# A change to a kernel

A Trainium2 kernel in raw Bass. Each change is traced through the code before it is run; then its result is given, and at the end why.

## The inputs

From the reference program:

~~~python
kernel_name = 'mk_seq_postln_d1_jaxref_r4_944a29'
_drawn_inputs = setup_inputs
def setup_inputs(seed: int=0):
    np.random.seed(seed)
    _w = jnp.asarray
    def _L0_attn_setup():
        import jax, jax.numpy as jnp
        import numpy as np
        BATCH, SEQ, D_MODEL, N_HEADS, D_HEAD = (2, 512, 512, 16, 128)
        ATTN_SCALE = np.sqrt(D_HEAD).astype(np.float32)
        IGNORE = jnp.float32(-100000.0)
        key = jax.random.key(seed)
        ks = jax.random.split(key, 5)
        init = 1.0 / np.sqrt(D_MODEL)
        return {'x': jax.random.normal(ks[0], (BATCH, SEQ, D_MODEL), jnp.float32), 'W_Q': jax.random.normal(ks[1], (N_HEADS, D_MODEL, D_HEAD), jnp.float32) * init, 'W_K': jax.random.normal(ks[2], (N_HEADS, D_MODEL, D_HEAD), jnp.float32) * init, 'W_V': jax.random.normal(ks[3], (N_HEADS, D_MODEL, D_HEAD), jnp.float32) * init, 'W_O': jax.random.normal(ks[4], (N_HEADS, D_HEAD, D_MODEL), jnp.float32) * init, 'b_Q': jnp.zeros((N_HEADS, D_HEAD), jnp.float32), 'b_K': jnp.zeros((N_HEADS, D_HEAD), jnp.float32), 'b_V': jnp.zeros((N_HEADS, D_HEAD), jnp.float32), 'b_O': jnp.zeros((D_MODEL,), jnp.float32)}
    _L0_attn_in = _L0_attn_setup()
    def _L0_ffn_setup():
        import jax, jax.numpy as jnp
        import numpy as np
        D_MODEL = 512
        D_FF = 2048
        def absmean_quant(w):
            scale = jnp.mean(jnp.abs(w))
            mask = (jnp.abs(w) >= scale * 0.7).astype(w.dtype)
            return jnp.sign(w) * mask
        key = jax.random.key(seed)
        k_x, k_w1, k_w2 = jax.random.split(key, 3)
        x = jax.random.normal(k_x, (4, 1024, D_MODEL), dtype=jnp.float32)
        w1 = jax.random.normal(k_w1, (D_FF, D_MODEL), dtype=jnp.float32)
        b1 = jnp.zeros((D_FF,), dtype=jnp.float32)
        w2 = jax.random.normal(k_w2, (D_MODEL, D_FF), dtype=jnp.float32)
        b2 = jnp.zeros((D_MODEL,), dtype=jnp.float32)
        return {'x': x, 'w1': w1, 'b1': b1, 'w2': w2, 'b2': b2}
    _L0_ffn_in = _L0_ffn_setup()
    _d = {'L0_attn_x': _L0_attn_in['x'], 'L0_attn_W_Q': _L0_attn_in['W_Q'], 'L0_attn_W_K': _L0_attn_in['W_K'], 'L0_attn_W_V': _L0_attn_in['W_V'], 'L0_attn_W_O': _L0_attn_in['W_O'], 'L0_attn_b_Q': _L0_attn_in['b_Q'], 'L0_attn_b_K': _L0_attn_in['b_K'], 'L0_attn_b_V': _L0_attn_in['b_V'], 'L0_attn_b_O': _L0_attn_in['b_O'], 'L0_ffn_w1': _L0_ffn_in['w1'], 'L0_ffn_b1': _L0_ffn_in['b1'], 'L0_ffn_w2': _L0_ffn_in['w2'], 'L0_ffn_b2': _L0_ffn_in['b2']}
    _x0 = _d['L0_attn_x']
    _d['L0_attn_x'] = jax.random.normal(jax.random.fold_in(jax.random.key(seed), 1), (1, 2048, 512), dtype=_x0.dtype)
    del _x0
    return _d
def setup_inputs(seed=0):
    import zlib
    import numpy as np
    out = dict(_drawn_inputs(seed))
    spreads = {'L0_attn_b_Q': (0.0, 0.552),
     'L0_attn_b_K': (0.0, 0.8),
     'L0_attn_b_V': (0.0, 0.1),
     'L0_attn_b_O': (0.0, 0.1),
     'L0_ffn_b1': (0.0, 0.8),
     'L0_ffn_b2': (0.0, 0.8)}
    factors = {}
    for name, (base, spread) in spreads.items():
        noise = np.random.default_rng([zlib.crc32(name.encode()), seed]).standard_normal(out[name].shape)
        drawn = base * np.exp(spread * noise) if base else spread * noise
        out[name] = jnp.asarray(drawn.astype(out[name].dtype))
    for name, factor in factors.items():
        out[name] = (out[name] * factor).astype(out[name].dtype)
    return out
~~~

## The kernel

This version passes the check below. Parts that the changes do not touch are left out, as marked.

~~~python
from contextlib import ExitStack
import concourse.bass as bass
from concourse import mybir
F32 = mybir.dt.float32
F32R = mybir.dt.float32r
BF16 = mybir.dt.bfloat16
ALU = mybir.AluOpType
ACT = mybir.ActivationFunctionType
AX_X = mybir.AxisListType.X
P = 128
BANK = 512
EPS = 1e-5
MASKED = -1.0e5
GROUPS = 4
RING = 3
SRING = 4
PTRING = 4
UNITS = 60
HI_UNITS = 56
KTS = 40
EVENTS = 40
CARRY_U = 17
CARRY_K = 16
def event(g, j, b):
    return sum(4 * (n + 1) for n in range(g)) + j * (g + 1) + b
# ... lines 26 to 84 left out
def hi_index(order):
    units = [it[3] if it[0] == "kt" else it[2] for it in order if it[0] in ("q", "k", "vt", "v", "kt")]
    return {u: n for n, u in enumerate(units)}
class Map:
    ZONES = {"x": 64, "w": 18, "even": 24, "k": 16, "v": 16, "odd": 32, "pt": 16, "q": 16, "own": 5}
    def __init__(self, nc):
        self.nc, self.next = nc, {}
        at = -(-nc.sbuf_base // 64) * 64
        for zone, kib in self.ZONES.items():
            self.next[zone] = at
            at += kib * 1024
        self.start = dict(self.next)
        assert at <= nc.sbuf_usable_end
    def stage(self):
        self.next = {z: self.next[z] if z == "own" else a for z, a in self.start.items()}
    def put(self, zone, name, shape, dt=F32):
        size = 2 if dt == BF16 else 4
        for n in shape[1:]:
            size *= n
        t = self.nc.alloc_sbuf_tensor_at(name, shape, dt, offset=self.next[zone])
        self.next[zone] += -(-size // 32) * 32
        return t
def attention_stage(nc, sem, sbuf, banks, ident, H, T, DM, DH, xT, wq, wk, wv, bqkv, f1, f2, abs_sums, z_dram, rinv_dram):
    C = DM // P
    SCALE = float(DH) ** -0.5
    NEG = MASKED / SCALE
    assert DH == P and T == GROUPS * BANK and C == 4
    sb = sbuf.put
    x_hi = sb("x", "x_hi", [P, C, T], F32R)
    x_lo = sb("x", "x_lo", [P, C, T], F32R)
# ... lines 115 to 120 left out
    vt = sb("q", "vt", [P, BANK])
    probs_even = sb("even", "probs_even", [P, GROUPS, 3 * BANK])
    probs_odd = sb("odd", "probs_odd", [P, GROUPS, 4 * BANK])
# ... lines 124 to 127 left out
    w_raw = sb("w", "w_raw", [P, 3, C, DH])
    w_hi = sb("w", "w_hi", [P, 3, C, DH], F32R)
    w_lo = sb("w", "w_lo", [P, 3, C, DH], F32R)
    b_raw = sb("own", "b_raw", [P, 4])
# ... lines 132 to 141 left out
    rinv = sb("own", "rinv", [P, GROUPS])
    probs = [probs_even, probs_odd]
    score, ring, z_ps = banks[0:SRING], banks[SRING:SRING + RING], banks[SRING + RING]
    x_loaded = [sem(f"x_loaded{g}") for g in range(GROUPS)]
    x_hi_ready = sem("x_hi_ready")
    x_lo_ready = sem("x_lo_ready")
    first_w_loaded = sem("first_w_loaded")
    w_loaded = sem("w_loaded")
    w_part = sem("w_part")
    w_ready = sem("w_ready")
    consts = sem("consts")
    ring_full = sem("ring_full")
    ring_hi = sem("ring_hi")
    ring_lo = sem("ring_lo")
# ... lines 156 to 160 left out
    rinv_ready = sem("rinv_ready")
    rinv_saved = sem("rinv_saved")
    rinv_spread = sem("rinv_spread")
    z_stored = [sem(f"z_stored{n}") for n in range(2)]
    f_loaded = sem("f_loaded")
    f_summed = sem("f_summed")
    def load_weights(eng, h, loaded):
        for n, w in enumerate((wq, wk, wv)):
            eng.dma_start(w_raw[:, n, :, :], w[h, :, :].rearrange("(c p) e -> p c e", p=P)
                          ).then_inc(loaded, 16)
        eng.dma_start(b_raw[:, 0:3], bqkv[h, :, :]).then_inc(loaded, 16)
    def count(eng, s, per_head, h, n):
        if isinstance(h, int):
            if h * per_head + n > 0:
                eng.wait_ge(s, h * per_head + n)
        else:
            assert per_head + n > 0
            eng.wait_ge(s, h * per_head + n)
    def bank(first, u):
        return (u if first else u - CARRY_U) % RING
    def slot(first, m):
        return (m if first else m - CARRY_K) % PTRING
    def for_heads(eng, run):
        run(0, head_order(True), True)
        with eng.Fori(1, H) as h:
            run(h, head_order(False), False)
        run(H, tail_order(), False)
    LAST_VT = [it[2] for it in head_order(False) if it[0] == "vt"][-1] - CARRY_U
    last_vt = (H - 1) * UNITS + LAST_VT + 1
    def sync(sp, before_norm, before_tail):
        for g in range(GROUPS):
            blk = slice(g * BANK, (g + 1) * BANK)
            if g == 1:
                sp.wait_ge(first_w_loaded, 64)
            sp.dma_start(probs_odd[:, :, blk], xT.rearrange("(c p) t -> p c t", p=P)[:, :, blk]
                         ).then_inc(x_loaded[g], 16)
        f1_v, f2_v = (f.rearrange("(n p) d -> n p d", p=P) for f in (f1, f2))
        def load_ffn_slices(h):
            for n, f in enumerate((f1_v, f2_v)):
                count(sp, f_summed, 2, h, 0)
                sp.dma_start(f_raw[:, n, :], f[h, :, :]).then_inc(f_loaded, 16)
        def run(h, order, first):
            for it in order:
                if it[0] == "sum":
                    _, gp, carried = it
                    n = gp + 1 - (GROUPS if carried else 0)
                    count(sp, rinv_ready, GROUPS, h, n)
                    sp.dma_start(rinv_dram.rearrange("(p j) -> p j", p=P), rinv[:]).then_inc(rinv_saved, 16)
                    count(sp, rinv_saved, 16 * GROUPS, h, 16 * n)
                    sp.dma_start(rinv_all[:], rinv_dram.rearrange("(a q) -> a q", a=1).to_broadcast([P, BANK])
                                 ).then_inc(rinv_spread, 16)
                if it[0] == "norm":
                    _, gp, u, n = it
                    hz = h - 1 if gp == GROUPS - 1 else h
                    count(sp, ring_lo, UNITS, h, u + 1 - (0 if first else CARRY_U))
                    slot_z = gp % 2
                    sp.dma_start(z_dram[gp, :, :, hz, :].rearrange("i e q -> e i q"),
                                 z_out[:, slot_z, :].rearrange("e (i q) -> e i q", q=P)
                                 ).then_inc(z_stored[slot_z], 16)
        def run_last(h, order, first):
            run(h, order[:-1], first)
            sp.wait_ge(ring_lo, last_vt)
            before_norm(sp)
            run(h, order[-1:], first)
# ... lines 225 to 234 left out
    def gpsimd(pool):
# ... lines 236 to 241 left out
            pool.affine_select(out=m[:], in_=m[:], compare_op=ALU.not_equal, fill=1.0, base=0,
                               pattern=[[-1, P]], channel_multiplier=1).then_inc(consts, 1)
        pool.affine_select(out=mask_bf[:], in_=mask_bf[:], compare_op=ALU.is_ge, fill=NEG, base=0,
                           pattern=[[-1, P]], channel_multiplier=1).then_inc(consts, 1)
        def split(h):
            if isinstance(h, int):
                pool.wait_ge(first_w_loaded, 64)
            else:
                pool.wait_ge(w_loaded, h * 64)
            pool.tensor_tensor(b_cur[:, 0:3], b_raw[:, 0:3], zeros[:, 0:3], ALU.add).then_inc(w_part, 1)
            for n in range(3):
                pool.tensor_scalar(w_hi[:, n, :, :], w_raw[:, n, :, :], 1.0, 0.0, ALU.mult, ALU.add
                                   ).then_inc(w_part, 1)
                pool.wait_ge(w_part, h * 6 + (2 * n + 2))
                last = pool.tensor_tensor(w_lo[:, n, :, :], w_raw[:, n, :, :],
                                          w_hi[:, n, :, :].bitcast(F32), ALU.subtract)
                last.then_inc(w_part if n < 2 else w_ready, 1)
        split(0)
        with pool.Fori(1, H) as h:
            pool.wait_ge(w_part, h * 6)
            pool.wait_ge(w_ready, h)
            load_weights(pool, h, w_loaded)
            pool.wait_ge(ring_lo, (h - 1) * UNITS + (LAST_VT + 1))
            split(h)
    def scalar(act):
        def hi_part(out, src, bias=None):
            if bias is None:
                return nc.scalar.activation(out, src, ACT.Copy)
            return nc.scalar.activation(out, src, ACT.Identity, bias=bias)
        load_weights(act, 0, first_w_loaded)
        def x_part(g):
            blk = slice(g * BANK, (g + 1) * BANK)
            act.wait_ge(x_loaded[g], 16)
            hi_part(x_hi[:, :, blk], probs_odd[:, :, blk]).then_inc(x_hi_ready, 1)
        x_part(0)
        x_part(1)
        def run(h, order, first):
            off = 0 if first else CARRY_U
            for it in order:
                kind, g = it[0], it[1]
                if kind in ("q", "k", "vt", "v"):
                    u = it[2]
                    src = ring[bank(first, u)]
                    count(act, ring_full, UNITS, h, u + 1 - off)
                    if kind == "q":
                        i = hi_part(q_hi[:], src[:], b_cur[:, 0:1])
                    elif kind == "k":
                        i = hi_part(k_hi[:, g * BANK:(g + 1) * BANK], src[:], b_cur[:, 1:2])
                    elif kind == "vt":
                        i = hi_part(vt[:, 0:BANK // 2], src[:, 0:BANK // 2], b_cur[:, 2:3])
                    else:
                        i = hi_part(v_hi[:, g * BANK:(g + 1) * BANK], src[:])
                    i.then_inc(ring_hi, 1)
                    if first and kind == "v" and g == 0:
                        x_part(2)
                        x_part(3)
                elif kind == "kt":
                    _, _, kt, u, m, _ = it
                    c0 = max(0, kt - 4 * g) * P
                    count(act, ring_full, UNITS, h, u + 1 - off)
                    hi_part(pt_hi[:, slot(first, m), c0:], ring[bank(first, u)][:, c0:]
                            ).then_inc(ring_hi, 1)
                elif kind == "exp":
                    _, _, j, b, e = it
                    w = P * (j + 1) if b == g else BANK
                    hh = 4 * g + j + 1 - (16 if e < 0 else 0)
                    count(act, max_ready, 4 * GROUPS, h, hh)
                    nc.scalar.activation(probs[g % 2][:, j, b * BANK:b * BANK + w],
                                         score[e % SRING][:, 0:w], ACT.Exp,
                                         bias=neg_max[:, g % 2, j:j + 1], scale=SCALE,
                                         accum_out=sums[:, g % 2, j, b:b + 1]).then_inc(exp_done, 1)
        for_heads(act, run)
    def vector(dve):
        def x_part(g):
            blk = slice(g * BANK, (g + 1) * BANK)
            dve.wait_ge(x_hi_ready, g + 1)
            dve.tensor_tensor(x_lo[:, :, blk], probs_odd[:, :, blk], x_hi[:, :, blk].bitcast(F32),
                              ALU.subtract).then_inc(x_lo_ready, 1)
        x_part(0)
        x_part(1)
        def run(h, order, first):
            off = 0 if first else CARRY_U
            hi_off = 0 if first else CARRY_K
            hi = hi_index(order)
            for it in order:
                kind, g = it[0], it[1]
                if kind in ("q", "k", "vt", "v"):
# ... lines 329 to 341 left out
                        i = dve.tensor_scalar(vt[:, BANK // 2:], src[:, BANK // 2:], b_cur[:, 2:3], None,
                                              ALU.add)
                    else:
                        i = dve.tensor_tensor(v_lo[:, blk], src[:], v_hi[:, blk].bitcast(F32),
                                              ALU.subtract)
                    i.then_inc(ring_lo, 1)
                    if first and kind == "v" and g == 0:
                        x_part(2)
                        x_part(3)
                elif kind == "kt":
                    _, _, kt, u, m, _ = it
                    c0 = max(0, kt - 4 * g) * P
                    s = slot(first, m)
                    count(dve, ring_hi, HI_UNITS, h, hi[u] + 1 - hi_off)
                    dve.tensor_tensor(pt_lo[:, s, c0:], ring[bank(first, u)][:, c0:],
                                      pt_hi[:, s, c0:].bitcast(F32), ALU.subtract).then_inc(ring_lo, 1)
                elif kind == "norm":
                    _, gp, u, n = it
# ... lines 360 to 364 left out
                    dve.tensor_tensor(z_out[:, gp % 2, :].rearrange("e (j p) -> e j p", p=P),
                                      z_ps[:].rearrange("e (j p) -> e j p", p=P),
                                      rinv_all[:].rearrange("e (p j) -> e j p", p=P), ALU.mult
                                      ).then_inc(ring_lo, 1)
                elif kind == "s":
                    _, _, j, b, e = it
# ... lines 371 to 391 left out
                        else abs_sums[:, n, h:h + 1]
                    dve.tensor_reduce(column, f_raw[:, n, :], AX_X, ALU.add,
                                      apply_absolute_value=True).then_inc(f_summed, 1)
        for_heads(dve, run)
    def tensor(pe, fill):
        pe.wait_ge(consts, 7)
        def project(out, n, g):
            blk = slice(g * BANK, (g + 1) * BANK)
            for c in range(C):
                nc.tensor.matmul(out, w_hi[:, n, c, :], x_hi[:, c, blk], start=(c == 0), stop=False)
                nc.tensor.matmul(out, w_hi[:, n, c, :], x_lo[:, c, blk], start=False, stop=False)
                last = nc.tensor.matmul(out, w_lo[:, n, c, :], x_hi[:, c, blk], start=False,
                                        stop=(c == C - 1))
            return last
        def run(h, order, first):
            off = 0 if first else CARRY_U
            for it in order:
                kind, g = it[0], it[1]
                if kind in ("q", "k", "vt", "v"):
                    u = it[2]
                    out = ring[bank(first, u)]
                    if first and g == 0 and kind != "vt" and kind != "v":
                        pe.wait_ge(w_part, 3 if kind == "q" else 5)
                    if kind == ("vt" if first else "q") and g == 0:
                        pe.wait_ge(w_ready, h + 1)
                    if kind == "q" and first:
                        pe.wait_ge(x_lo_ready, g + 1)
                    count(pe, ring_lo, UNITS, h, u - RING + 1 - off)
                    if kind == "v":
                        u_vt = [x[2] for x in order if x[0] == "vt" and x[1] == g][0]
                        count(pe, ring_lo, UNITS, h, u_vt + 1 - off)
                        for t in range(GROUPS):
                            last = nc.tensor.transpose(out[:, t * P:(t + 1) * P],
                                                       vt[:, t * P:(t + 1) * P], ident[:])
                    else:
                        last = project(out[:], ("q", "k", "vt").index(kind), g)
                    last.then_inc(ring_full, 1)
                elif kind == "kt":
                    _, _, kt, u, m, carried = it
                    count(pe, ring_lo, UNITS, h, u - RING + 1 - off)
                    count(pe, exp_done, EVENTS, h, event(g, 3, kt // 4) + 1 + carried)
                    for j in range(max(0, kt - 4 * g), GROUPS):
                        last = nc.tensor.transpose(ring[bank(first, u)][:, j * P:(j + 1) * P],
                                                   probs[g % 2][:, j, kt * P:(kt + 1) * P], ident[:])
                    last.then_inc(ring_full, 1)
                elif kind == "fill":
                    fill(pe)
                elif kind == "pv":
# ... lines 440 to 448 left out
                    if end:
                        last.then_inc(ring_full, 1)
                elif kind == "s":
                    _, _, j, b, e = it
# ... lines 453 to 463 left out
                    if b == g:
                        last = nc.tensor.matmul(out[:, w - P:w], ident_bf[:], mask_bf[:], start=False,
                                                stop=True)
                    last.then_inc(score_full, 1)
        for_heads(pe, run)
    return dict(
# ... lines 470 to 473 left out
def post_norm(nc, dve, var, r0, t1, t2, rstd, chain, base, root, root_ready, turn):
    dve.wait_ge(root_ready, turn)
    dve.reciprocal(r0, root).then_inc(chain, 1)
    dve.wait_ge(chain, base + 1)
    dve.tensor_tensor(t1, r0, r0, ALU.mult).then_inc(chain, 1)
    dve.wait_ge(chain, base + 2)
    dve.tensor_tensor(t2, t1, var, ALU.mult).then_inc(chain, 1)
    dve.wait_ge(chain, base + 3)
    dve.tensor_scalar(t1, t2, -0.5, 1.5, ALU.mult, ALU.add).then_inc(chain, 1)
    dve.wait_ge(chain, base + 4)
    dve.tensor_tensor(rstd, t1, r0, ALU.mult).then_inc(chain, 1)
    dve.wait_ge(chain, base + 5)
def projection_stage(nc, sem, sbuf, banks, before, H, T, DM, F, x, wo, bo, w1T, w2T, abs_sums, w1_t, w2_t, z_dram,
                     x1_dram):
    TILES = T // P
    PAIRS = TILES // 2
    HALF = F * (DM // P) // PAIRS
    WO_PARTS = 8
    HP = H // WO_PARTS
    FILL = H // 4
# ... lines 494 to 497 left out
    zt_raw = sb("w", "zt_raw", [P, H, P])
    zt_hi = [None, None]
    zt_lo = [None, None]
    zt_hi[0] = sb("even", "zt_hi0", [P, H, P], F32R)
    zt_lo[0] = sb("even", "zt_lo0", [P, H, P], F32R)
    zt_hi[1] = sb("even", "zt_hi1", [P, H, P], F32R)
    zt_lo[1] = sb("k", "zt_lo1", [P, H, P], F32R)
# ... lines 505 to 526 left out
    z_loaded = sem("z_loaded")
    z_hi_ready = sem("z_hi_ready")
    z_lo_ready = sem("z_lo_ready")
# ... lines 530 to 553 left out
    w2_flat = w2_t[:].rearrange("p c d -> p (c d)")
    def after(eng, s, value, least):
        if least > 0:
            eng.wait_ge(s, value)
    def for_pairs(eng, pair, before_last=None):
        pair(0, 0)
        with eng.Fori(1, PAIRS - 1) as it:
            pair(it, 1)
        pair(PAIRS - 1, PAIRS - 1, before_last)
    def load_z(sp, i, least):
        after(sp, z_lo_ready, i, least)
        sp.dma_start(zt_raw[:], z_dram.rearrange("g i e h q -> (g i) e h q")[i, :, :, :]
                     ).then_inc(z_loaded, 16)
    def first_loads(sp):
        for n in range(WO_PARTS):
            if n >= 2:
                sp.wait_ge(wo_lo_ready, n - 1)
            sp.dma_start(wo_raw[:, n % 2, :, :], wo_v[:, n * HP:(n + 1) * HP, :]
                         ).then_inc(wo_loaded[n % 2], 16)
            if n == 1:
                sp.wait_ge(*before["group_stored"](0))
                load_z(sp, 0, 0)
    def second_loads(sp):
        sp.dma_start(bo_all[:], bo.rearrange("(a d) -> a d", a=1).to_broadcast([P, DM])
                     ).then_inc(bo_loaded, 16)
        load_z(sp, 1, 1)
    def sync(sp, before_last):
        sp.wait_ge(before["ring_lo"], before["all_heads_units"])
        sp.wait_ge(before["f_summed"], 2 * H)
        def pair(it, least, before_last=None):
            for p in range(2):
                if p == 1 and before_last:
                    before_last()
                i = it * 2 + p
                if isinstance(it, int) and i == 1:
                    for s in before["z_stored"]:
                        sp.wait_ge(s, before["stores"])
                if not (isinstance(it, int) and i in (0, TILES - 1)):
                    load_z(sp, i + 1, 2 * least + p + 1)
                after(sp, xb_ready, i - 1, 2 * least + p - 1)
                sp.dma_start(x_t[:, p, :], x_v[i, :, :]).then_inc(x_loaded[p], 16)
                after(sp, ternary, i, 2 * least + p)
                if p == 0:
                    sp.dma_start(f_raw[:], w1T[it, :, :]).then_inc(f_loaded, 16)
                else:
                    sp.dma_start(f_raw[:].rearrange("p (a d) -> p a d", d=DM), w2_v[it, :, :, :]
                                 ).then_inc(f_loaded, 16)
        for_pairs(sp, pair, before_last)
    def gpsimd(pool):
        def split(hi, lo, raw, hi_ready, lo_ready, count):
            pool.tensor_scalar(hi, raw, 1.0, 0.0, ALU.mult, ALU.add).then_inc(hi_ready, 1)
            pool.wait_ge(hi_ready, count)
            pool.tensor_tensor(lo, raw, hi.bitcast(F32), ALU.subtract).then_inc(lo_ready, 1)
        pool.wait_ge(before["ring_lo"], before["last_vt"])
        for n in range(WO_PARTS):
            pool.wait_ge(wo_loaded[n % 2], 16 * (n // 2 + 1))
            hs = slice(n * HP, (n + 1) * HP)
            split(wo_hi[:, hs, :], wo_lo[:, hs, :], wo_raw[:, n % 2, :, :], wo_hi_ready, wo_lo_ready, n + 1)
        pool.wait_ge(before["ring_lo"], before["all_heads_units"])
        pool.wait_ge(z_loaded, 16)
        split(zt_hi[0][:], zt_lo[0][:], zt_raw[:], z_hi_ready, z_lo_ready, 1)
        pool.wait_ge(bo_loaded, 16)
        def pair(it, least, before_last=None):
            for p in range(2):
                if p == 1 and before_last:
                    before_last()
                i = it * 2 + p
                pool.wait_ge(x_loaded[p], it * 16 + 16)
                after(pool, r_ready, i - 1, 2 * least + p - 1)
                pool.tensor_tensor(xb_t[:, p, :], x_t[:, p, :], bo_all[:], ALU.add).then_inc(xb_ready, 1)
                pool.wait_ge(x1_ready, i + 1)
                pool.dma_start(x1_v[i, :, :], x1_t[:, p, :]).then_inc(x1_stored[p], 16)
        for_pairs(pool, pair)
    def root_of(act, i):
        act.wait_ge(var_ready, i + 1)
        nc.scalar.activation(root, var, ACT.Sqrt).then_inc(root_ready, 1)
    def scalar(act, before_last):
        def z_part(i, p):
            act.wait_ge(z_loaded, i * 16 + 16)
            nc.scalar.activation(zt_hi[p][:], zt_raw[:], ACT.Copy).then_inc(z_hi_ready, 1)
        def pair(it, least, before_last=None):
            for p in range(2):
                if p == 1 and before_last:
                    before_last()
                i = it * 2 + p
                if not (isinstance(it, int) and i == TILES - 1):
                    after(act, out_full, i, 2 * least + p)
                    z_part(i + 1, 1 - p)
                if not (isinstance(it, int) and i == TILES - 1):
                    root_of(act, i)
        for_pairs(act, pair, before_last)
    def finish(dve, it, p, least):
        i = it * 2 + p
        post_norm(nc, dve, var, r0, t1, t2, rstd, ln_chain, i * 5, root, root_ready, i + 1)
        after(dve, x1_stored[p], it * 16, least)
        dve.tensor_scalar(x1_t[:, p, :], r_t[:], mv[:, 0, 0:1], rstd, ALU.subtract, ALU.mult
                          ).then_inc(x1_ready, 1)
    def vector(dve, before_last):
        def z_part(i, p):
            dve.wait_ge(z_hi_ready, i + 1)
            dve.tensor_tensor(zt_lo[p][:], zt_raw[:], zt_hi[p][:].bitcast(F32), ALU.subtract
                              ).then_inc(z_lo_ready, 1)
        def thresholds():
            dve.wait_ge(total_ready, 1)
            dve.tensor_scalar(thr[:], sum_ps, 1.0 / (F * DM), 0.7, ALU.mult, ALU.mult).then_inc(scale_ready, 1)
            dve.wait_ge(scale_ready, 1)
            dve.tensor_scalar(neg_thr[:], thr[:], -1.0, None, ALU.mult).then_inc(thr_ready, 1)
            dve.wait_ge(thr_ready, 1)
        dve.memset(ones[:], 1.0).then_inc(ones_ready, 1)
        dve.tensor_reduce(sums[:], abs_sums[:], AX_X, ALU.add).then_inc(sums_ready, 1)
        def pair(it, least, before_last=None):
            for p in range(2):
                if p == 1 and before_last:
                    before_last()
                i = it * 2 + p
                if not (isinstance(it, int) and i == TILES - 1):
                    z_part(i + 1, 1 - p)
                if isinstance(it, int) and i == 0:
                    thresholds()
                dve.wait_ge(out_full, i + 1)
                dve.wait_ge(xb_ready, i + 1)
                after(dve, x1_ready, i, 2 * least + p)
                dve.tensor_tensor(r_t[:], out_ps[p][:], xb_t[:, p, :], ALU.add).then_inc(r_ready, 1)
                dve.wait_ge(r_ready, i + 1)
                dve.bn_stats(st[:], r_t[:]).then_inc(ln_step, 1)
                dve.wait_ge(f_loaded, i * 16 + 16)
                dve.tensor_scalar(below[:], f_raw[:], neg_thr[:, p:p + 1], None, ALU.is_le
                                  ).then_inc(below_ready, 1)
                dve.wait_ge(ln_step, i * 2 + 1)
                dve.wait_ge(below_ready, i + 1)
                flat = (w1_flat, w2_flat)[p]
                dve.scalar_tensor_tensor(out=flat[:, bass.ds(it * HALF, HALF)], in0=f_raw[:],
                                         scalar=thr[:, p:p + 1], in1=below[:], op0=ALU.is_ge,
                                         op1=ALU.subtract).then_inc(ternary, 1)
                dve.bn_aggr(mv[:, 0, :], st[:]).then_inc(ln_step, 1)
                dve.wait_ge(ln_step, i * 2 + 2)
                dve.tensor_scalar(var, mv[:, :, 1], EPS, None, ALU.add).then_inc(var_ready, 1)
                if not (isinstance(it, int) and i == TILES - 1):
                    finish(dve, it, p, least)
        for_pairs(dve, pair, before_last)
    def tile_heads(pe, it, p, heads):
        for h in heads:
            if isinstance(it, int) and it == 0 and p == 0 and h % HP == 0:
                pe.wait_ge(wo_lo_ready, h // HP + 1)
            if isinstance(it, int) and it == 0 and p == 0 and h == 0:
                pe.wait_ge(z_lo_ready, 1)
            a_hi, a_lo = zt_hi[p][:, h, :], zt_lo[p][:, h, :]
            nc.tensor.matmul(out_ps[p][:], a_hi, wo_hi[:, h, :], start=(h == 0), stop=False)
            nc.tensor.matmul(out_ps[p][:], a_hi, wo_lo[:, h, :], start=False, stop=False)
            last = nc.tensor.matmul(out_ps[p][:], a_lo, wo_hi[:, h, :], start=False, stop=(h == H - 1))
            if h == H - 1:
                last.then_inc(out_full, 1)
    def tensor(pe, before_last):
        def pair(it, least, before_last=None):
            for p in range(2):
                if p == 1 and before_last:
                    before_last()
                i = it * 2 + p
                if isinstance(it, int) and i == 0:
                    tile_heads(pe, it, p, range(FILL, H))
                    pe.wait_ge(ones_ready, 1)
                    pe.wait_ge(sums_ready, 1)
                    nc.tensor.matmul(sum_ps, ones[:], sums[:], start=True, stop=True).then_inc(total_ready, 1)
                else:
                    pe.wait_ge(z_lo_ready, i + 1)
                    after(pe, r_ready, i - 1, 2 * least + p - 1)
                    tile_heads(pe, it, p, range(H))
        for_pairs(pe, pair, before_last)
# ... lines 722 to 726 left out
def ffn_stage(nc, sem, sbuf, banks, ident, b2_all, before, T, DM, F, w1_t, w2_t, b1T, b2, x1_dram, out):
    C = DM // P
    FT = F // P
    LAG = 3
    HRING = 4
# ... lines 732 to 769 left out
    def after(eng, s, value, least):
        if least > 0:
            eng.wait_ge(s, value)
    def for_groups(eng, group):
        group(0, 0)
        with eng.Fori(1, GROUPS - 1) as g:
            group(g, 1)
        group(GROUPS - 1, GROUPS - 1)
    def load_first(sp):
        for s in before["x1_stored"]:
            sp.wait_ge(s, 16 * GROUPS // 2)
        sp.dma_start(x1[:], x1_v[0, :, :, :]).then_inc(x1_loaded, 16)
    def sync(sp):
# ... lines 783 to 785 left out
        for s in before["x1_stored"]:
            sp.wait_ge(s, 16 * before["pairs"])
        def group(g, least):
            if not (isinstance(g, int) and g == GROUPS - 1):
                sp.wait_ge(t_lo, g * C + C)
                sp.wait_ge(x1b_ready, g * GROUPS + GROUPS)
                sp.dma_start(x1[:], x1_v[g + 1, :, :, :]).then_inc(x1_loaded, 16)
            for i in range(GROUPS):
                sp.wait_ge(y_ready, g * GROUPS + (i + 1))
                sp.dma_start(out_v[g, :, i, :], y_t[:, i, :]).then_inc(y_stored, 16)
        for_groups(sp, group)
        sp.wait_ge(y_stored, 16 * GROUPS * GROUPS)
    def gpsimd(pool):
        pool.wait_ge(before["out_full"], before["tiles"])
        pool.wait_ge(bias_loaded, 32)
        def group(g, least):
            pool.wait_ge(x1_loaded, g * 16 + 16)
            after(pool, r_ready, g * GROUPS, least)
            for i in range(GROUPS):
                last = pool.tensor_tensor(x1b[:, i, :], x1[:, i, :], b2_all[:], ALU.add)
                last.then_inc(x1b_ready, 1)
        for_groups(pool, group)
    def transposed_hi(act, g):
        for c in range(C):
            act.wait_ge(t_full, g * C + (c + 1))
            nc.scalar.activation(xt_hi[:, c, :], tp[c][:], ACT.Copy).then_inc(t_hi, 1)
    def scalar(act):
        act.wait_ge(bias_loaded, 32)
        def root_of(turn, least):
            if least > 0:
                act.wait_ge(var_ready, turn)
                nc.scalar.activation(root, var, ACT.Sqrt).then_inc(root_ready, 1)
        def group(g, least):
            for f in range(FT):
                if f == LAG:
                    if isinstance(g, int) and g == 0:
                        before["last_root"](act)
                    root_of(g, least)
                act.wait_ge(up_full, g * FT + (f + 1))
                after(act, h_lo_ready, g * FT + (f - 1), least * FT + f - 1)
                nc.scalar.activation(g_t[:, f % 2, :], up[f % 2][:], ACT.Gelu, bias=b1_all[:, f:f + 1]
                                     ).then_inc(gelu_done, 1)
            if not (isinstance(g, int) and g == GROUPS - 1):
                transposed_hi(act, g + 1)
        for_groups(act, group)
        root_of(GROUPS, GROUPS)
    def transposed_lo(dve, g):
        for c in range(C):
            dve.wait_ge(t_hi, g * C + (c + 1))
            dve.tensor_tensor(xt_lo[:, c, :], tp[c][:], xt_hi[:, c, :].bitcast(F32), ALU.subtract
                              ).then_inc(t_lo, 1)
    def vector(dve):
        def finish(turn, least):
            if least > 0:
                post_norm(nc, dve, var, r0, t1, t2, rstd, ln_chain, turn * 5 - 5, root, root_ready, turn)
                for i in range(GROUPS):
                    dve.tensor_scalar(y_t[:, i, :], r_t[:, i, :], mv[:, i, 0:1], rstd[:, i:i + 1], ALU.subtract,
                                      ALU.mult).then_inc(y_ready, 1)
        def group(g, least):
            for f in range(FT):
                if f == LAG:
                    if isinstance(g, int) and g == 0:
                        before["last_finish"](dve)
                    finish(g, least)
                dve.wait_ge(gelu_done, g * FT + (f + 1))
                dve.tensor_copy(h_hi[:, f % HRING, :], g_t[:, f % 2, :]).then_inc(h_hi_ready, 1)
                dve.wait_ge(h_hi_ready, g * FT + (f + 1))
                dve.tensor_tensor(h_lo[:, f % HRING, :], g_t[:, f % 2, :],
                                  h_hi[:, f % HRING, :].bitcast(F32), ALU.subtract).then_inc(h_lo_ready, 1)
            if not (isinstance(g, int) and g == GROUPS - 1):
                transposed_lo(dve, g + 1)
            dve.wait_ge(x1b_ready, g * GROUPS + GROUPS)
            after(dve, y_ready, g * GROUPS, least)
            after(dve, y_stored, g * 16 * GROUPS, least)
            for i in range(GROUPS):
                dve.wait_ge(acc_full, g * GROUPS + (i + 1))
                dve.tensor_tensor(r_t[:, i, :], acc[i][:], x1b[:, i, :], ALU.add).then_inc(r_ready, 1)
                dve.wait_ge(r_ready, g * GROUPS + (i + 1))
                dve.bn_stats(st[:, i, :], r_t[:, i, :]).then_inc(stats_ready, 1)
            dve.wait_ge(stats_ready, g * GROUPS + GROUPS)
            dve.memset(small[:, 6, :], 0.0)
            for i in range(GROUPS):
                dve.bn_aggr(mv[:, i, :], st[:, i, :]).then_inc(aggr_ready, 1)
            dve.wait_ge(aggr_ready, g * GROUPS + GROUPS)
            dve.tensor_scalar(var, mv[:, :, 1], EPS, None, ALU.add).then_inc(var_ready, 1)
        for_groups(dve, group)
        finish(GROUPS, GROUPS)
    def transpose_group(pe, g, least):
        pe.wait_ge(x1_loaded, g * 16 + 16)
        for c in range(C):
            if c >= 2:
                after(pe, gelu_done, g * FT + (c - 3), (least - 1) * FT + 1)
            for i in range(GROUPS):
                last = nc.tensor.transpose(tp[c][:, i * P:(i + 1) * P],
                                           x1[:, i, c * P:(c + 1) * P], ident[:])
            last.then_inc(t_full, 1)
    def tensor(pe):
        def first_product(g, f, least):
            after(pe, gelu_done, g * FT + (f - 1), least * FT + f - 1)
            for c in range(C):
                w = w1_t[:, c, f * P:(f + 1) * P]
                nc.tensor.matmul(up[f % 2][:], w, xt_hi[:, c, :], start=(c == 0), stop=False)
                last = nc.tensor.matmul(up[f % 2][:], w, xt_lo[:, c, :], start=False, stop=(c == C - 1))
            last.then_inc(up_full, 1)
        def second_product(g, f, least, tiles=range(GROUPS)):
            pe.wait_ge(h_lo_ready, g * FT + (f + 1))
            for i in tiles:
                if isinstance(g, int) and g == 0 and f == 0 and i == 0:
                    pe.wait_ge(before["ternary"], before["tiles"])
                    pe.wait_ge(before["r_ready"], before["tiles"])
                if f == 0:
                    after(pe, r_ready, g * GROUPS + (i + 1 - GROUPS), (least - 1) * GROUPS + i + 1)
                tok = slice(i * P, (i + 1) * P)
                nc.tensor.matmul(acc[i][:], h_hi[:, f % HRING, tok], w2_t[:, f, :], start=(f == 0), stop=False)
                last = nc.tensor.matmul(acc[i][:], h_lo[:, f % HRING, tok], w2_t[:, f, :], start=False,
                                        stop=(f == FT - 1))
                if f == FT - 1:
                    last.then_inc(acc_full, 1)
        def group(g, least):
            if isinstance(g, int) and g == 0:
                pe.wait_ge(before["ternary"], before["tiles"] - 1)
            pe.wait_ge(t_lo, g * C + C)
            for f in range(FT):
                first_product(g, f, least)
                if f >= LAG:
                    second_product(g, f - LAG, least)
            if not (isinstance(g, int) and g == GROUPS - 1):
                transpose_group(pe, g + 1, least + 1)
            if isinstance(g, int) and g == GROUPS - 1:
                second_product(g, FT - LAG, least)
                for i in range(GROUPS):
                    for f in range(FT - LAG + 1, FT):
                        second_product(g, f, least, (i,))
            else:
                for f in range(FT - LAG, FT):
                    second_product(g, f, least)
        for_groups(pe, group)
    return dict(
        sync=sync, gpsimd=gpsimd, scalar=scalar, vector=vector, tensor=tensor, load_first=load_first,
        transpose_group=transpose_group, transposed_hi=transposed_hi, transposed_lo=transposed_lo)
def layer(nc, a, out):
    T, DM = a["x"].shape
    H, _, DH = a["wq"].shape
    F = a["b1T"].shape[0] * a["b1T"].shape[1]
    z_dram = nc.dram_tensor("z_scratch", (GROUPS, GROUPS, DH, H, P), F32, kind="Internal").ap()
    rinv_dram = nc.dram_tensor("rinv_scratch", (BANK,), F32, kind="Internal").ap()
    x1_dram = nc.dram_tensor("x1_scratch", (T, DM), F32, kind="Internal").ap()
    with ExitStack() as ctx:
        def sem(name):
            return ctx.enter_context(nc.semaphore(name))
        banks = [ctx.enter_context(nc.psum_tensor(f"bank{n}", [P, BANK], F32)) for n in range(8)]
# ... lines 937 to 949 left out
        with nc.Block() as block:
            @block.sync
            def _(sp):
                attention["sync"](sp, projection["first_loads"], projection["second_loads"])
                projection["sync"](sp, lambda: ffn["load_first"](sp))
                ffn["sync"](sp)
            @block.gpsimd
            def _(pool):
                attention["gpsimd"](pool)
                projection["gpsimd"](pool)
                ffn["gpsimd"](pool)
            @block.scalar
            def _(act):
                attention["scalar"](act)
                projection["scalar"](act, lambda: ffn["transposed_hi"](act, 0))
                ffn["scalar"](act)
            @block.vector
            def _(dve):
                attention["vector"](dve)
                projection["vector"](dve, lambda: ffn["transposed_lo"](dve, 0))
                ffn["vector"](dve)
            @block.tensor
            def _(pe):
                attention["tensor"](pe, projection["first_heads"])
                projection["tensor"](pe, lambda: ffn["transpose_group"](pe, 0, 0))
                ffn["tensor"](pe)
def kernel(**inputs):
# ... lines 977 to 979 left out
    def get(name):
        return np.asarray(inputs["L0_" + name])
    x = get("attn_x")[0]
    w1, w2 = get("ffn_w1"), get("ffn_w2")
    F, DM = w1.shape
# ... lines 985 to 993 left out
    aps = {n: nc.dram_tensor("in_" + n, v.shape, mybir.dt.from_np(v.dtype), kind="ExternalInput").ap()
           for n, v in arrays.items()}
    out = nc.dram_tensor("out", x.shape, F32, kind="ExternalOutput").ap()
# ... lines 997 to 1000 left out
~~~

## The check

Each version is built for the chip and then run in the instruction-level simulator with its race detector on. The run must end, and the outputs must be finite and agree with the reference within bounds. A version can fail by a data race, a semaphore race, a deadlock, NaN or inf, wrong values, a read of memory that it has not written, or a refusal by the build. The simulator fills memory that was never written with NaN and refuses most reads of bytes that still belong to an earlier tile.

## Change 1, to the kernel above

~~~diff
--- before.py
+++ after.py
@@ -145,7 +145,9 @@
     x_loaded = [sem(f"x_loaded{g}") for g in range(GROUPS)]
     x_hi_ready = sem("x_hi_ready")
     x_lo_ready = sem("x_lo_ready")
-    first_w_loaded = sem("first_w_loaded")
+    first_q_loaded = sem("first_q_loaded")
+    first_kv_loaded = sem("first_kv_loaded")
+    first_q_split = sem("first_q_split")
     w_loaded = sem("w_loaded")
     w_part = sem("w_part")
     w_ready = sem("w_ready")
@@ -164,11 +166,12 @@
     z_stored = [sem(f"z_stored{n}") for n in range(2)]
     f_loaded = sem("f_loaded")
     f_summed = sem("f_summed")
-    def load_weights(eng, h, loaded):
-        for n, w in enumerate((wq, wk, wv)):
+    def load_weights(eng, h, q_loaded, kv_loaded):
+        eng.dma_start(w_raw[:, 0, :, :], wq[h, :, :].rearrange("(c p) e -> p c e", p=P)).then_inc(q_loaded, 16)
+        eng.dma_start(b_raw[:, 0:3], bqkv[h, :, :]).then_inc(q_loaded, 16)
+        for n, w in ((1, wk), (2, wv)):
             eng.dma_start(w_raw[:, n, :, :], w[h, :, :].rearrange("(c p) e -> p c e", p=P)
-                          ).then_inc(loaded, 16)
-        eng.dma_start(b_raw[:, 0:3], bqkv[h, :, :]).then_inc(loaded, 16)
+                          ).then_inc(kv_loaded, 16)
     def count(eng, s, per_head, h, n):
         if isinstance(h, int):
             if h * per_head + n > 0:
@@ -191,7 +194,7 @@
         for g in range(GROUPS):
             blk = slice(g * BANK, (g + 1) * BANK)
             if g == 1:
-                sp.wait_ge(first_w_loaded, 64)
+                sp.wait_ge(first_kv_loaded, 32)
             sp.dma_start(probs_odd[:, :, blk], xT.rearrange("(c p) t -> p c t", p=P)[:, :, blk]
                          ).then_inc(x_loaded[g], 16)
         f1_v, f2_v = (f.rearrange("(n p) d -> n p d", p=P) for f in (f1, f2))
@@ -245,22 +248,25 @@
                            pattern=[[-1, P]], channel_multiplier=1).then_inc(consts, 1)
         def split(h):
             if isinstance(h, int):
-                pool.wait_ge(first_w_loaded, 64)
+                pool.wait_ge(first_q_loaded, 32)
             else:
                 pool.wait_ge(w_loaded, h * 64)
             pool.tensor_tensor(b_cur[:, 0:3], b_raw[:, 0:3], zeros[:, 0:3], ALU.add).then_inc(w_part, 1)
-            for n in range(3):
+            if isinstance(h, int):
+                pool.wait_ge(first_kv_loaded, 32)
+            for n in range(1 if isinstance(h, int) else 0, 3):
                 pool.tensor_scalar(w_hi[:, n, :, :], w_raw[:, n, :, :], 1.0, 0.0, ALU.mult, ALU.add
                                    ).then_inc(w_part, 1)
-                pool.wait_ge(w_part, h * 6 + (2 * n + 2))
+                pool.wait_ge(w_part, h * 6 + 2 * n if not isinstance(h, int) else 2 * n)
                 last = pool.tensor_tensor(w_lo[:, n, :, :], w_raw[:, n, :, :],
                                           w_hi[:, n, :, :].bitcast(F32), ALU.subtract)
                 last.then_inc(w_part if n < 2 else w_ready, 1)
         split(0)
+        pool.wait_ge(first_q_split, 2)
         with pool.Fori(1, H) as h:
-            pool.wait_ge(w_part, h * 6)
+            pool.wait_ge(w_part, h * 6 - 2)
             pool.wait_ge(w_ready, h)
-            load_weights(pool, h, w_loaded)
+            load_weights(pool, h, w_loaded, w_loaded)
             pool.wait_ge(ring_lo, (h - 1) * UNITS + (LAST_VT + 1))
             split(h)
     def scalar(act):
@@ -268,13 +274,13 @@
             if bias is None:
                 return nc.scalar.activation(out, src, ACT.Copy)
             return nc.scalar.activation(out, src, ACT.Identity, bias=bias)
-        load_weights(act, 0, first_w_loaded)
-        def x_part(g):
+        load_weights(act, 0, first_q_loaded, first_kv_loaded)
+        def x_part(g, cs=slice(0, C)):
             blk = slice(g * BANK, (g + 1) * BANK)
             act.wait_ge(x_loaded[g], 16)
-            hi_part(x_hi[:, :, blk], probs_odd[:, :, blk]).then_inc(x_hi_ready, 1)
-        x_part(0)
-        x_part(1)
+            hi_part(x_hi[:, cs, blk], probs_odd[:, cs, blk]).then_inc(x_hi_ready, 1)
+        for c in (0, 2):
+            x_part(0, slice(c, c + 2))
         def run(h, order, first):
             off = 0 if first else CARRY_U
             for it in order:
@@ -292,6 +298,8 @@
                     else:
                         i = hi_part(v_hi[:, g * BANK:(g + 1) * BANK], src[:])
                     i.then_inc(ring_hi, 1)
+                    if first and kind == "k" and g == 0:
+                        x_part(1)
                     if first and kind == "v" and g == 0:
                         x_part(2)
                         x_part(3)
@@ -312,13 +320,18 @@
                                          accum_out=sums[:, g % 2, j, b:b + 1]).then_inc(exp_done, 1)
         for_heads(act, run)
     def vector(dve):
-        def x_part(g):
+        def x_part(g, cs=slice(0, C)):
             blk = slice(g * BANK, (g + 1) * BANK)
-            dve.wait_ge(x_hi_ready, g + 1)
-            dve.tensor_tensor(x_lo[:, :, blk], probs_odd[:, :, blk], x_hi[:, :, blk].bitcast(F32),
+            dve.wait_ge(x_hi_ready, g + 2 if g else cs.start // 2 + 1)
+            dve.tensor_tensor(x_lo[:, cs, blk], probs_odd[:, cs, blk], x_hi[:, cs, blk].bitcast(F32),
                               ALU.subtract).then_inc(x_lo_ready, 1)
-        x_part(0)
-        x_part(1)
+        dve.wait_ge(first_q_loaded, 32)
+        dve.tensor_copy(w_hi[:, 0, :, :], w_raw[:, 0, :, :]).then_inc(first_q_split, 1)
+        dve.wait_ge(first_q_split, 1)
+        dve.tensor_tensor(w_lo[:, 0, :, :], w_raw[:, 0, :, :], w_hi[:, 0, :, :].bitcast(F32), ALU.subtract
+                          ).then_inc(first_q_split, 1)
+        for c in (0, 2):
+            x_part(0, slice(c, c + 2))
         def run(h, order, first):
             off = 0 if first else CARRY_U
             hi_off = 0 if first else CARRY_K
@@ -345,6 +358,8 @@
                         i = dve.tensor_tensor(v_lo[:, blk], src[:], v_hi[:, blk].bitcast(F32),
                                               ALU.subtract)
                     i.then_inc(ring_lo, 1)
+                    if first and kind == "k" and g == 0:
+                        x_part(1)
                     if first and kind == "v" and g == 0:
                         x_part(2)
                         x_part(3)
@@ -395,9 +410,11 @@
         for_heads(dve, run)
     def tensor(pe, fill):
         pe.wait_ge(consts, 7)
-        def project(out, n, g):
+        def project(out, n, g, in_halves):
             blk = slice(g * BANK, (g + 1) * BANK)
             for c in range(C):
+                if in_halves and c == 2:
+                    pe.wait_ge(x_lo_ready, 2)
                 nc.tensor.matmul(out, w_hi[:, n, c, :], x_hi[:, c, blk], start=(c == 0), stop=False)
                 nc.tensor.matmul(out, w_hi[:, n, c, :], x_lo[:, c, blk], start=False, stop=False)
                 last = nc.tensor.matmul(out, w_lo[:, n, c, :], x_hi[:, c, blk], start=False,
@@ -411,11 +428,13 @@
                     u = it[2]
                     out = ring[bank(first, u)]
                     if first and g == 0 and kind != "vt" and kind != "v":
-                        pe.wait_ge(w_part, 3 if kind == "q" else 5)
+                        pe.wait_ge(w_part, 1 if kind == "q" else 3)
+                    if first and g == 0 and kind == "q":
+                        pe.wait_ge(first_q_split, 2)
                     if kind == ("vt" if first else "q") and g == 0:
                         pe.wait_ge(w_ready, h + 1)
                     if kind == "q" and first:
-                        pe.wait_ge(x_lo_ready, g + 1)
+                        pe.wait_ge(x_lo_ready, g + 2 if g else 1)
                     count(pe, ring_lo, UNITS, h, u - RING + 1 - off)
                     if kind == "v":
                         u_vt = [x[2] for x in order if x[0] == "vt" and x[1] == g][0]
@@ -424,7 +443,7 @@
                             last = nc.tensor.transpose(out[:, t * P:(t + 1) * P],
                                                        vt[:, t * P:(t + 1) * P], ident[:])
                     else:
-                        last = project(out[:], ("q", "k", "vt").index(kind), g)
+                        last = project(out[:], ("q", "k", "vt").index(kind), g, first and g == 0 and kind == "q")
                     last.then_inc(ring_full, 1)
                 elif kind == "kt":
                     _, _, kt, u, m, carried = it
@@ -606,12 +625,13 @@
             pool.tensor_tensor(lo, raw, hi.bitcast(F32), ALU.subtract).then_inc(lo_ready, 1)
         pool.wait_ge(before["ring_lo"], before["last_vt"])
         for n in range(WO_PARTS):
+            if n == WO_PARTS - 2:
+                pool.wait_ge(before["ring_lo"], before["all_heads_units"])
+                pool.wait_ge(z_loaded, 16)
+                split(zt_hi[0][:], zt_lo[0][:], zt_raw[:], z_hi_ready, z_lo_ready, 1)
             pool.wait_ge(wo_loaded[n % 2], 16 * (n // 2 + 1))
             hs = slice(n * HP, (n + 1) * HP)
             split(wo_hi[:, hs, :], wo_lo[:, hs, :], wo_raw[:, n % 2, :, :], wo_hi_ready, wo_lo_ready, n + 1)
-        pool.wait_ge(before["ring_lo"], before["all_heads_units"])
-        pool.wait_ge(z_loaded, 16)
-        split(zt_hi[0][:], zt_lo[0][:], zt_raw[:], z_hi_ready, z_lo_ready, 1)
         pool.wait_ge(bo_loaded, 16)
         def pair(it, least, before_last=None):
             for p in range(2):
@@ -912,10 +932,9 @@
             if not (isinstance(g, int) and g == GROUPS - 1):
                 transpose_group(pe, g + 1, least + 1)
             if isinstance(g, int) and g == GROUPS - 1:
-                second_product(g, FT - LAG, least)
-                for i in range(GROUPS):
-                    for f in range(FT - LAG + 1, FT):
-                        second_product(g, f, least, (i,))
+                for i, lags in ((0, (3, 2)), (1, (3, 2)), (0, (1,)), (1, (1,)), (2, (3, 2, 1)), (3, (3, 2, 1))):
+                    for lag in lags:
+                        second_product(g, FT - lag, least, (i,))
             else:
                 for f in range(FT - LAG, FT):
                     second_product(g, f, least)
~~~

### Trace

1. The hunks in order.
 - Semaphores: `first_w_loaded` becomes `first_q_loaded`, `first_kv_loaded` and `first_q_split`.
 - `load_weights`: wq and biases increment one semaphore, wk and wv another.
 - Sync: x group 1 waits for `first_kv_loaded` 32.
 - Pool `split`: head 0 skips n=0, `w_part` waits are renumbered, and waits change before and in the loop.
 - ACT and DVE `x_part`: group 0 goes in two halves of c, and group 1 moves after k of g 0.
 - DVE splits the first wq into `w_hi[:, 0]` and `w_lo[:, 0]`.
 - PE: new thresholds on `w_part`, `first_q_split` and `x_lo_ready`, with one inside `project`.
 - Projection pool: the split of z tile 0 moves ahead of wo parts 6 and 7.
 - FFN PE: the order of the last products changes, touching `acc[i]` and `h_hi`/`h_lo` slots.

2. Load counts. Head 0 issues wq and b on `first_q_loaded`, 2*16 = 32, and wk and wv on `first_kv_loaded`, also 32. Every wait uses the full 32, which the Trainium skill's DMA page requires before data counts as landed. In the loop all four DMAs increment `w_loaded`, 64 per head, and `pool.wait_ge(w_loaded, h * 64)` matches for h=1, 2 and 15. Sync's wait at g == 1 needs only ACT's issues, and ACT issues them before any wait of its own.

3. Is `w_part` still numbered correctly? Head 0: b_cur gives 1. For n=1, hi gives 2, the wait is 2, and lo gives 3. For n=2, hi gives 4, the wait is 4, and lo increments `w_ready`. The total is 4. Head h starts at 6h-2, and b_cur gives 6h-1. Hi of n gives 6h+2n and the wait is `h * 6 + 2 * n`: for h=1 these are 6, 8, 10, and 10 is the loop's next wait, 2*6-2. For h=15 the start is 88 and the waits are 90, 92, 94. The conditional expression parses as (h*6+2n) or (2n). All agree.

4. First wq on DVE. `dve.tensor_copy(w_hi[:, 0...])` gives `first_q_split` 1. The wait for 1 stands before the subtraction, so the same-engine read after write has the semaphore that the Trainium skill's VectorE page asks for. Both operands are in SBUF on all 128 partitions, so start quadrants are equal. The FFN's `dve.tensor_copy(h_hi...)` is the same kind of split, with the result bitcast to F32 afterwards. Legal.

5. Can head 1 overwrite w_raw or w_hi early? Pool's loop DMA would overwrite `w_raw[:, 0]`, which DVE reads. `pool.wait_ge(first_q_split, 2)` precedes the loop and covers both DVE reads. Pool's own reads of `w_raw[:, 1]`, `w_raw[:, 2]` and `b_raw` are covered by `w_part` 4 and `w_ready` 1. Pool's rewrite of `w_hi[:, 0]` follows the unchanged wait on `ring_lo` for the last vt, so PE has finished with the old weights. Closed.

6. PE weight waits. q of g 0 waits for `w_part` 1 (b_cur) and `first_q_split` 2 (both parts of n=0). k waits for `w_part` 3, which is lo of n=1. vt waits for `w_ready` 1. b_cur reaches ACT and DVE through pool, PE, then `ring_full`. Every operand has its writer waited for.

7. x counts. ACT increments `x_hi_ready` as halves 1, 2, then g1=3, g2=4, g3=5. DVE waits for `cs.start // 2 + 1` = 1, 2, then g+2 = 3, 4, 5. `x_lo_ready` runs the same way. PE waits for 1 before q0, for 2 at c == 2, and for 3, 4, 5 before q1 to q3. c 0 and 1 read only slices in 0:2. k0 and vt0 come later on PE, after the wait for 2. No read is early.

8. Can moving x_part(1) deadlock? `head_order` is left out. ACT and DVE perform it after k of g 0; a q1 ahead of k0 would block, since PE's q1 waits for `x_lo_ready` 3. But `q_hi[:]` is one buffer written by each q, and the scores of g 0 need q0 together with k0, so q1 must follow k0. PE's k0 waits for pool's `w_part` 3, which does not need x_part(1). ACT's x_part(1) waits only for `x_loaded[1]`, and DVE's only for ACT's third increment. The chain has no cycle.

9. Staging in probs_odd. Group 1's raw x is in columns 512 to 1023, which exp of g=1, b=1 overwrites. That exp needs scores from q1, which needs `x_lo_ready` 3, hence both ACT's and DVE's reads. Groups 2 and 3 occupy columns 1024 upward, and their x_parts keep their place after v0. Group 0's columns are read before PE's q0 completes. Closed.

10. Moved z split. Pool does wo parts 0 to 5, making `wo_lo_ready` 6. Sync's part 6 waits for 5 and part 7 for 6, so `first_loads` ends without parts 6 and 7 being split. It issues `load_z(sp, 0, 0)` after part 1, so the producer of `z_loaded` 16 is not behind pool. Could `ring_lo` reaching `all_heads_units` require parts 6 or 7? PE's `tile_heads` needs `wo_lo_ready` 7 only at h=12. The projection's own call starts at `range(FILL, H)` with FILL=4, so the fill in attention has heads 0 to 3, needing 1 and 2. The fill's body and the tail order are left out, but the threshold for z is the same value as before. No cycle appears.

11. What relied on `z_lo_ready` 1 meaning that all wo parts were split? `load_z(sp, 1, 1)` writes `zt_raw`, whose reads are the z split itself. ACT and DVE z_part(1) write `zt_hi[1]` and `zt_lo[1]`, not wo buffers. Within one stage `put` advances the zone pointer, so wo_raw has its own bytes there. The ternary writes by DVE follow `out_full` 1, which needs PE's heads 14 and 15 and thus `wo_lo_ready` 8. Later x1 stores are issued by pool after its splits. `z_hi_ready` cannot be met by ACT's increment in pool's wait: z tile 1 loads only after `z_lo_ready` 1. Closed on the printed lines.

12. FFN tail. FT=16, so lags 3, 2, 1 are f=13, 14, 15. The order is i0: 13, 14; i1: 13, 14; i0: 15; i1: 15; i2: 13, 14, 15; i3: 13, 14, 15. Each tile gets each f once. `acc_full` increments at f=15 in order i=0, 1, 2, 3, giving 13, 14, 15, 16 for g=3, as DVE's waits expect. Slots f%4 are 1, 2, 3, and no h write follows f=15 in this group. Waits on `h_lo_ready` are 62, 63, 64, each before its read. `start` was at f=0; interleaving is between separate banks `acc[0]` and `acc[1]`, so no accumulation bits are cleared. DVE reads `acc[0]` only after its f=15 product, while PE writes other banks. Correct.

13. Weighing. No SBUF tensor is added, and two more semaphores are a small growth. No fault was found. The riskiest new access is head 1's weight DMA over `w_raw[:, 0]`, now read by DVE, and `pool.wait_ge(first_q_split, 2)` closes it. Residual doubt rests on the left-out fill and tail lines beside the moved z split. The forecast is a pass.

Verdict before the run: it passes the check (chance of passing: 90 in 100).

### Result

The version passed the check.

## Why change 1 passed

A near version failed with a data race:

~~~text
RaceCondition: Single-core race (core 0)
WRITE(w_raw_66) without proper synchronization with prior op READ(w_raw_66) which is DVE instruction #2, but this WRITE is only synchronized with DVE instructions through #0. The current op is SDMA packets on SWDGE queue 0 (qPoolDynamic) engines 0,1,2,3,4,5,6,7,8,9,10,11,12,13,14,15 (#0 on engine 0).
Prior Instruction I-1465 : DVE TensorTensor wait:S[first_q_split]>=1 out=[dt.float32r@w_lo_68_set:[[1536, 128], [1, 512]]] in=[dt.float32@w_raw_66_set:[[1536, 128], [1, 512]], dt.float32@w_hi_67_set:[[1536, 128], [1, 512]]] op=AluOpType.subtract  update:S[first_q_split]++1
[cut]
~~~

From that version to this one:

~~~diff
--- before.py
+++ after.py
@@ -263,4 +263,5 @@
                 last.then_inc(w_part if n < 2 else w_ready, 1)
         split(0)
+        pool.wait_ge(first_q_split, 2)
         with pool.Fori(1, H) as h:
             pool.wait_ge(w_part, h * 6 - 2)
~~~

The easiest place to break is `w_raw[:, 0, :, :]`. Before the change Pool made both reads of head 0's wq itself, and its `w_part` and `w_ready` waits before `load_weights` covered them. Now DVE makes them, in `dve.tensor_copy(w_hi[:, 0, :, :], ...)` and in the subtraction into `w_lo[:, 0, :, :]`, while Pool still issues head 1's load over the same bytes.

The remaining waits cover only Pool's own work. At h=1, `pool.wait_ge(w_part, h * 6 - 2)` asks for 4: b_cur, two parts for n=1 and the high part for n=2. `w_ready` 1 is the low part for n=2. None of these increments comes from DVE. `pool.wait_ge(first_q_split, 2)` is met only after the copy and the subtraction have both completed.

The near version lacks exactly that line. Its message names the pair: the WRITE of `w_raw_66` by SDMA packets on `qPoolDynamic` against the READ by I-1465, the DVE TensorTensor that waits for `first_q_split`>=1 and increments it.

The deciding rule is that a DMA may overwrite a buffer that another engine than its issuer reads only after a wait that this reader's completion feeds. The message shows it; the Trainium skill's overview adds that engines synchronize only through semaphores. The pass does not establish the chip's behaviour: not run there.

The trace in hindsight. The forecast was right. Step 5 decided it: it named head 1's DMA over `w_raw[:, 0]` and closed it with `pool.wait_ge(first_q_split, 2)`, the one line the near version lacks. The recounts hold: `w_part` ends head 0 at 4, h=15 waits for 90, 92 and 94, and the last `h_lo_ready` waits are 62, 63 and 64. Step 8 inferred that q1 follows k0 although `head_order` is left out, and step 10 left the fill body and tail order open. The pass settles for the simulator that neither gives a deadlock or a race.

To carry over. When part of a split moves to another engine, list the buffers it reads and check that the engine issuing the next DMA over them has a wait that the new reader's last increment feeds, because its old waits may count only its own work.
